# A change to a kernel

A Trainium2 kernel in raw Bass. Each change is traced through the code before it is run; then its result is given, and at the end why.

## The inputs

From the reference program:

~~~python
kernel_name = 'mk_perceiver_d1_seqx_r4_2d76fa'
~~~

The reference program's inputs, by name, type and shape:

~~~text
x: float32 [64, 32, 256]
ctx_1024: float32 [64, 257, 256]
L0_xattn_w_q: float32 [256, 1024]
L0_xattn_w_k: float32 [256, 1024]
L0_xattn_w_v: float32 [256, 1024]
L0_xattn_w_o: float32 [1024, 256]
L0_attn_Wq: float32 [256, 256]
L0_attn_Wk: float32 [256, 256]
L0_attn_Wv: float32 [256, 256]
L0_attn_Wo: float32 [256, 256]
L0_attn_bo: float32 [256]
L0_ffn_w_gate: float32 [704, 256]
L0_ffn_w_up: float32 [704, 256]
L0_ffn_w_down: float32 [256, 704]
~~~

## The kernel

This version passes the check below. Parts that the changes do not touch are left out, as marked.

~~~python
from contextlib import ExitStack
import concourse.bass as bass
from concourse import mybir
P = 128
ALU = mybir.AluOpType
ACT = mybir.ActivationFunctionType
F32 = mybir.dt.float32
U32 = mybir.dt.uint32
BF16 = mybir.dt.bfloat16
AX_X = mybir.AxisListType.X
LN_EPS = 1e-5
MASK_ADD = -10000.0
# ... lines 13 to 20 left out
class Chain:
    def __init__(self, eng, sem, per_tile):
        self.eng, self.sem, self.per_tile = eng, sem, per_tile
    def begin(self, tile):
        self.base, self.n = tile * self.per_tile, 0
    def __call__(self, ins):
        self.n += 1
        assert self.n <= self.per_tile
        ins.then_inc(self.sem, 1)
        self.eng.wait_ge(self.sem, self.base + self.n)
    def later(self, ins):
        self.n += 1
        ins.then_inc(self.sem, 1)
    def sync(self):
        self.eng.wait_ge(self.sem, self.base + self.n)
    def end(self):
        assert self.n == self.per_tile, (self.n, self.per_tile)
def perceiver_layer(nc, x, ctx_1024, xw_q, xw_k, xw_v, xw_o, sw_q, sw_k, sw_v, sw_o, sb_o,
                    w_gate, w_up, w_down, out):
    B, SQ, D = x.shape
    SK = ctx_1024.shape[1]
    XI = xw_q.shape[1]
    F = w_gate.shape[0]
    H = 16
    XD, SD = XI // H, D // H
    N = B * SQ
    T = N // P
    BT = P // SQ
    KD = D // P
    XP = XI // P
    FC = -(-F // P)
    FR = F - (FC - 1) * P
    NB, FB = D // QBLK, F // QBLK
# ... lines 54 to 56 left out
    HT = P // SD
    with ExitStack() as ctx:
        def sb(name, shape, dt=F32):
            return ctx.enter_context(nc.sbuf_tensor(name, shape, dt))
# ... lines 61 to 70 stand in the diff
        ident = sb("ident", [P, P])
        xwq = sb("xwq", [P, KD, XI])
        xwk = sb("xwk", [P, KD, XI])
        xwv = sb("xwv", [P, KD, XI])
        xwo = sb("xwo", [P, XP, D])
        swq, swk, swv, swo = (sb(n, [P, KD, D]) for n in ("swq", "swk", "swv", "swo"))
        bo_rows = sb("bo_rows", [P, D])
        wgT = sb("wgT", [P, KD, F])
        wuT = sb("wuT", [P, KD, F])
        wdT = sb("wdT", [P, FC, D])
        neg_half = sb("neg_half", [P, T])
        key_mask = sb("key_mask", [P, SK])
# ... lines 83 to 88 stand in the diff
        NS = T - 1 - W0
        WB = -(-NBLK // NS)
        WS = WB * QBLK
        w_raw = sb("w_raw", [P, NS * WS])
        w_cur, w_pow, w_xn = sb("w_cur", [P, WS]), sb("w_pow", [P, WS]), sb("w_xn", [P, WS])
        w_amax, w_scale, w_inv = sb("w_amax", [P, WB]), sb("w_scale", [P, WB]), sb("w_inv", [P, WB])
        s_dw, s_wq = sem("weight_steps"), sem("weight_slice_quantised")
        needs_all_keys = sb("needs_all_keys", [P, 1], mybir.dt.int32)
        n_stats, n_mv, n_ve, n_rstd = sb("n_stats", [P, T, 6]), sb("n_mv", [P, T, 2]), sb("n_ve", [P, T]), \
            sb("n_rstd", [P, T])
        n_shift = sb("n_shift", [P, T])
        a_v = sb("a_v", [P, H, SD + 1])
        f_hqT = sb("f_hqT", [P, FC, P])
        s_load, s_known = sem("later_weights_loaded"), sem("needs_all_keys_known")
        s_clear = sem("pads_cleared")
# ... lines 104 to 111 left out
        for at, dst in ((w_gate_at, wgT), (w_up_at, wuT)):
# ... lines 113 to 124 left out
        def statistics(part, step):
# ... lines 126 to 129 left out
            nc.vector.tensor_scalar(n_ve[:, t0:t1], n_mv[:, t0:t1, 1], LN_EPS, None, ALU.add).then_inc(s_n_ve, 1)
# ... lines 131 to 151 left out
        def cross_attention():
            with ExitStack() as st1:
                def psb(name, shape, dt=F32):
                    return st1.enter_context(nc.sbuf_tensor("x_" + name, shape, dt))
# ... lines 156 to 191 left out
                s_s, s_sh, s_e, s_p = sem("scores"), sem("shifted"), sem("exp_ready"), sem("probsT_ready")
# ... lines 193 to 199 left out
                s_fin = sem("bound_steps")
# ... lines 201 to 203 left out
                def sp_program(sp):
# ... lines 205 to 210 left out
                    def load_weight(dst, w, done):
                        sp.dma_start(dst[:], w.rearrange("(c p) n -> p c n", p=P)).then_inc(done, 16)
# ... lines 213 to 224 left out
                    for at, w in ((w_gate_at, w_gate), (w_up_at, w_up)):
                        dst = w_raw[:, at:at + FC * D].rearrange("p (c d) -> p c d", c=FC)
                        sp.dma_start(dst[:, 0:FC - 1, :],
                                     w[0:(FC - 1) * P, :].rearrange("(c p) d -> p c d", p=P)).then_inc(s_w, 16)
                        sp.dma_start(dst[0:FR, FC - 1, :], w[(FC - 1) * P:F, :]).then_inc(s_w, 16)
                    sp.dma_start(w_raw[:, w_down_at:w_down_at + KD * F].rearrange("p (c f) -> p c f", c=KD),
                                 w_down.rearrange("(c p) f -> p c f", p=P)).then_inc(s_w, 16)
                    for dst, w in ((swq, sw_q), (swk, sw_k), (swv, sw_v), (swo, sw_o)):
                        sp.dma_start(dst[:], w.rearrange("(c p) n -> p c n", p=P)).then_inc(s_load, 16)
# ... lines 234 to 238 left out
                def pool_program(pool):
                    def masks():
# ... lines 241 to 243 left out
                        for g in range(HG):
                            rows = slice(g * SQ, (g + 1) * SQ)
# ... lines 246 to 250 left out
                        pool.sem_inc(s_const_ready, 1)
                    def blanks():
# ... lines 253 to 260 left out
                        nc.gpsimd.memset(wdT[:, FC - 1, :], 0.0).then_inc(s_clear, 1)
                        nc.gpsimd.memset(a_v[:], 1.0).then_inc(s_clear, 1)
                        nc.gpsimd.memset(f_hqT[:], 0.0).then_inc(s_clear, 1)
                        nc.gpsimd.memset(key_copies[:], 0.0)
                        step(nc.gpsimd.memset(causal_rows[:], 0.0))
                        step(nc.gpsimd.affine_select(out=causal_rows[0:SQ], in_=causal_rows[0:SQ],
                                                     compare_op=ALU.is_ge, fill=NEG_HUGE, base=0,
                                                     pattern=[[0, BT], [1, SQ]], channel_multiplier=-1))
                        step(nc.gpsimd.affine_select(out=key_copies[:], in_=key_copies[:],
                                                     compare_op=ALU.not_equal, fill=1.0, base=0,
                                                     pattern=[[0, H], [1, SQ]], channel_multiplier=-1))
                        step(nc.gpsimd.affine_select(out=head_rows[:], in_=head_rows[:], compare_op=ALU.is_ge,
# ... lines 273 to 278 stand in the diff
                    nc.gpsimd.affine_select(out=ident[:], in_=ident[:], compare_op=ALU.not_equal, fill=1.0,
                                            base=0, pattern=[[-1, P]], channel_multiplier=1)
                    step(nc.gpsimd.memset(neg_half[:], -0.5))
                    for part, (t0, t1) in enumerate(PARTS):
# ... lines 283 to 291 left out
                def pe_program(pe):
# ... lines 293 to 318 left out
                    def scores(t):
                        pe.wait_ge(s_qc, t + 1)
                        pe.wait_ge(s_kc, t + 1)
                        pe.wait_ge(s_kca, t + 1)
                        for j in range(XP):
                            for b in range(BT):
                                last = nc.tensor.matmul(bank[0][b * SQ:(b + 1) * SQ, j * 2 * SQ:(j + 1) * 2 * SQ],
                                                        qT[:, j, b * SQ:(b + 1) * SQ],
                                                        kb[:, j, b].rearrange("p h k -> p (h k)"),
                                                        start=True, stop=True, tile_position=(0, b * SQ))
                        last.then_inc(s_s, 1)
                    def project_v(t, last_o):
                        if last_o is not None:
                            pe.wait_ge(s_oc, last_o)
                        for half in range(2):
                            for k in range(KD):
                                last = nc.tensor.matmul(bank45[:, half, :], xcT[:, KD + k, :],
                                                        xwv[:, k, half * 512:(half + 1) * 512],
                                                        start=(k == 0), stop=(k == KD - 1))
                        last.then_inc(s_v, 1)
                    def weigh(t, spread):
# ... lines 340 to 344 left out
                        for h in range(H):
                            j, half = h // 2, (h % 2) * XD
                            for b in range(BT):
                                rows = slice(b * SQ, (b + 1) * SQ)
# ... lines 349 to 352 left out
                    def output(t):
                        pe.wait_ge(s_oc, t + 1)
                        for j in range(XP):
                            last = nc.tensor.matmul(bank67[:, 0, 0:D], oT[:, j].rearrange("p b q -> p (b q)"),
                                                    xwo[:, j, :], start=(j == 0), stop=(j == XP - 1))
                        last.then_inc(s_y, 1)
# ... lines 359 to 409 left out
                def act_program(act):
                    def turned(src):
                        return src.rearrange("p (k n) -> p k n", n=P)
                    def copy_xc(t):
                        act.wait_ge(s_t, t + 1)
                        nc.scalar.copy(xcT[:], turned(bank[1][:])).then_inc(s_tc, 1)
                    def copy_q(t):
                        act.wait_ge(s_q, t + 1)
                        act.wait_ge(s_qu, t + 1)
                        nc.scalar.copy(qT[:].rearrange("p (a j) n -> p a (j n)", a=2), bank67[:]).then_inc(s_qc, 1)
# ... lines 420 to 422 left out
                    def copy_v(t):
                        act.wait_ge(s_v, t + 1)
                        nc.scalar.copy(v[:].rearrange("p (a n) -> p a n", a=2), bank45[:]).then_inc(s_vc, 1)
# ... lines 426 to 433 left out
                    def spread_k(t):
                        act.wait_ge(s_k, t + 1)
                        for i in range(2):
                            rows = slice(i * XD, (i + 1) * XD)
# ... lines 438 to 440 left out
                    act.wait_ge(s_c[0], 16 * BT)
# ... lines 442 to 446 left out
                    act.wait_ge(s_c[1], 16 * BT)
# ... lines 448 to 459 left out
                    act.wait_ge(s_c[2], 16 * BT)
# ... lines 461 to 474 left out
                    act.wait_ge(s_clear, 3)
                    for n, (parts, rows, width, dst) in enumerate(groups):
                        act.wait_ge(s_wt, n + 1)
                        nc.scalar.copy(dst, wt_bank[n % len(wt_bank)][0:rows, 0:width]).then_inc(s_wtc, 1)
                def dve_program(dve):
                    def tile_of(buf, t):
                        return buf[:, bass.ds(t, 1), :].rearrange("p o d -> p (o d)")
                    def normalise(t):
                        nc.vector.tensor_scalar(xn[:], tile_of(xall, t), mv[:, bass.ds(t, 1), 0:1].rearrange(
                            "p o e -> p (o e)"), rstd[:, bass.ds(t, 1)], ALU.subtract, ALU.mult).then_inc(s_xn, 1)
                    def spread_k(t):
                        dve.wait_ge(s_k, t + 1)
                        for i in range(2):
                            rows = slice(i * XD, (i + 1) * XD)
# ... lines 489 to 491 left out
                    def softmax_shift(t):
# ... lines 493 to 498 left out
                        nc.vector.tensor_tensor(pr[:], pr[:], pm[:].unsqueeze(2).to_broadcast([P, H, SQ]),
                                                ALU.subtract).then_inc(s_sh, 1)
# ... lines 501 to 522 left out
                    def add_residual(t):
                        dve.wait_ge(s_y, t + 1)
                        nc.vector.tensor_tensor(tile_of(xall, t), bank67[:, 0, 0:D], tile_of(xall, t),
                                                ALU.add).then_inc(s_x1, 1)
# ... lines 527 to 530 left out
                    def row_statistics(part):
# ... lines 532 to 540 left out
                        dve.sem_inc(s_ve, 1)
# ... lines 542 to 565 left out
                    dve.sem_inc(s_x1, 1)
                    dve.sem_inc(s_qu, 1)
# ... lines 568 to 582 left out
                    nc.vector.tensor_copy(reach[:], bank[1][:, 0:XP]).then_inc(s_colc, 1)
# ... lines 584 to 597 left out
                    step.begin(T - 1)
                    softmax_shift(T - 1)
                    softmax_divide(T - 1)
                    turn_probs()
# ... lines 602 to 611 stand in the diff
                    n_step.begin(0)
                    dve.wait_ge(s_n_st, T - 1)
                    statistics(0, n_step)
                    add_residual(T - 1)
                    dve.wait_ge(s_hb, 1)
                    fin(nc.vector.tensor_reduce(tops[0:XP, 1:2], bank[0][0:XP, 0:2], AX_X, ALU.max))
                    dve.sem_inc(s_tops, 1)
# ... lines 619 to 629 left out
                    dve.sem_inc(s_known, 1)
# ... lines 631 to 634 left out
        def all_keys():
            with ExitStack() as st1:
                def psb(name, shape, dt=F32):
                    return st1.enter_context(nc.sbuf_tensor("g_" + name, shape, dt))
# ... lines 639 to 658 left out
                sc = psb("scores", [P, 2, SK])
# ... lines 660 to 693 left out
                def sp_program(sp):
                    with failed(sp):
                        sp.dma_start(xall[:], x_dram).then_inc(s_xl, 16)
                        sp.sem_inc(s_yd, 16)
# ... lines 698 to 715 left out
                def pe_program(pe):
                    with failed(pe):
# ... lines 718 to 726 left out
                        pe.sem_inc(s_ct, 1)
                        with pe.Fori(0, B) as b:
# ... lines 729 to 761 left out
                            def scores(g):
                                for r in range(HG):
                                    h = g * HG + r
                                    last = nc.tensor.matmul(bank[1 + g % 2][r * SQ:(r + 1) * SQ, 0:SK], qz[:, h, :],
                                                            kT[:, h // 2, :], start=True, stop=True,
                                                            tile_position=(0, r * SQ))
                                last.then_inc(s_s, 1)
# ... lines 769 to 795 left out
                def act_program(act):
                    with failed(act):
# ... lines 798 to 802 left out
                        act.sem_inc(s_kvc, 1)
                        act.sem_inc(s_yc, 1)
                        with act.Fori(0, B) as b:
                            act.wait_ge(s_ct, b + 2)
                            nc.scalar.copy(ctxT[:], keys[:, :, 0:SK]).then_inc(s_cc, 1)
                            for n in range(NKV):
                                act.wait_ge(s_kv, b * NKV + n + 1)
                                if n < XP:
                                    nc.scalar.copy(kT[:, n, :], bank45[:, n % 2, 0:SK]).then_inc(s_kvc, 1)
                                else:
                                    c, half = divmod(n - XP, 2)
                                    m = crows(c)
                                    nc.scalar.copy(v[0:m, c, half * VH:(half + 1) * VH],
                                                   bank45[0:m, n % 2, 0:VH]).then_inc(s_kvc, 1)
# ... lines 817 to 831 left out
                            nc.scalar.copy(y[:], bank67[0:SQ, 1, 0:D]).then_inc(s_yc, 1)
                        act.wait_ge(s_n_shift, 3)
                def dve_program(dve):
                    with failed(dve):
# ... lines 836 to 844 left out
                        nc.vector.tensor_scalar(ve[:], mv[:, :, 1], LN_EPS, None, ALU.add).then_inc(s_ve, 1)
                        dve.wait_ge(s_rstd, 1)
                        for t in range(T):
                            if t >= 2:
                                dve.wait_ge(s_xt, t - 1)
                            nc.vector.tensor_scalar(xn[:, t % 2, :], xall[:, t, :], mv[:, t, 0:1], rstd[:, t:t + 1],
                                                    ALU.subtract, ALU.mult).then_inc(s_xn, 1)
# ... lines 852 to 855 left out
                        with dve.Fori(0, B) as b:
                            step.begin(b)
                            dve.wait_ge(s_q, b + 1)
                            for half in range(2):
                                rows = slice(half * XD, (half + 1) * XD)
                                nc.vector.tensor_copy(
                                    qz[rows, :, :].rearrange("p (j o) q -> p o j q", o=2)[:, half],
                                    bank[0][rows, 0:XP * SQ].rearrange("p (j q) -> p j q", j=XP)).then_inc(s_qc, 1)
                            for g in range(G):
# ... lines 865 to 874 left out
                                dve.sem_inc(s_p, 1)
                            step.end()
                        dve.wait_ge(s_yl, 16)
                        nc.vector.tensor_tensor(xall[:].rearrange("p t d -> p (t d)"),
                                                xall[:].rearrange("p t d -> p (t d)"),
                                                xnT[:].rearrange("p k n -> p (k n)"), ALU.add).then_inc(s_x1, 1)
# ... lines 881 to 885 left out
                        n_step = Chain(dve, s_n, 1)
# ... lines 887 to 890 left out
        def rest():
            with ExitStack() as st2:
                def psb(name, shape, dt=F32):
                    return st2.enter_context(nc.sbuf_tensor(name, shape, dt))
# ... lines 895 to 901 stand in the diff
                a_inv = psb("a_inv", [P, H])
                a_o = psb("a_o", [P, D])
                a_oT = psb("a_oT", [P, KD, P])
                a_res = psb("a_res", [P, D])
                f_stats, f_mv, f_ve, f_rstd = psb("f_stats", [P, 6]), psb("f_mv", [P, 2]), psb("f_ve", [P, 1]), \
                    psb("f_rstd", [P, 1])
                f_xn = psb("f_xn", [P, D])
                f_grid_x = psb("f_grid_x", [P, D])
                f_amax_x, f_scale_x, f_inv_x = psb("f_amax_x", [P, NB]), psb("f_scale_x", [P, NB]), psb("f_inv_x", [P, NB])
                f_grid = psb("f_grid", [P, F])
                f_amax, f_scale, f_inv = psb("f_amax", [P, FB]), psb("f_scale", [P, FB]), psb("f_inv", [P, FB])
                f_xq = psb("f_xq", [P, D])
                f_xqT = psb("f_xqT", [P, KD, P])
                f_th = psb("f_tanh", [P, F])
# ... lines 916 to 919 left out
                s_a = sem("a_dve_steps")
# ... lines 921 to 923 left out
                s_a_qk, s_a_qc, s_a_kb = sem("a_qk_projected"), sem("a_qT_ready"), sem("a_kblocks_ready")
                s_a_v, s_a_vc = sem("a_v_projected"), sem("a_v_ready")
                s_a_s, s_a_sh, s_a_e = sem("a_scores"), sem("a_shifted"), sem("a_exp_ready")
                s_a_st, s_a_begun = sem("a_exp_turned"), sem("a_values_begun")
                s_a_o, s_a_oc = sem("a_out"), sem("a_out_ready")
# ... lines 929 to 935 left out
                s_f_xq, s_f_xt, s_f_xc = sem("f_xq_ready"), sem("f_xq_turned"), sem("f_xqT_ready")
                s_f_g, s_f_u, s_f_th, s_f_h = sem("f_gate"), sem("f_up"), sem("f_tanh_ready"), sem("f_hidden_ready")
                s_f_hq, s_f_ht, s_f_hc = sem("f_hq_ready"), sem("f_hq_turned"), sem("f_hqT_ready")
                s_f_d, s_f_out, s_stored = sem("f_down"), sem("f_out_ready"), sem("out_stored")
                A_STEPS, X_STEPS, F_STEPS = 2, 1 + 2 + 1 + 3 + 2, 2 + 3 + 2
                def steps(eng, step):
                    for t in range(-1, 3):
                        step(t, True, t >= 0, t >= 1, t >= 2, False)
                    with eng.Fori(3, T - 1) as t:
# ... lines 945 to 952 stand in the diff
                        sp.wait_ge(s_f_out, t + 2)
                        sp.dma_start(out_dram[:, bass.ds(t, 1), :].rearrange("p o d -> p (o d)"),
                                     f_out[:]).then_inc(s_stored, 16)
                    sp.wait_ge(s_stored, 16 * T + 16)
                def pool_program(pool):
                    def root(ve, rstd, ready, done, t):
                        pool.wait_ge(ready, t + 1)
                        nc.gpsimd.tensor_tensor(rstd[:], ve[:], neg_half[:, 0:1], ALU.pow).then_inc(done, 1)
                    def rescale_x(t):
                        pool.wait_ge(s_f_xr, t + 1)
                        if not (isinstance(t, int) and t == 0):
                            pool.wait_ge(s_f_xt, t)
                        nc.gpsimd.tensor_tensor(f_xq[:].rearrange("p (n e) -> p n e", e=QBLK),
                                                f_xn[:].rearrange("p (n e) -> p n e", e=QBLK),
                                                f_scale_x[:].unsqueeze(2).to_broadcast([P, NB, QBLK]),
                                                ALU.mult).then_inc(s_f_xq, 1)
                    def residual(t):
                        pool.wait_ge(s_x2, t + 1)
                        nc.gpsimd.tensor_tensor(a_res[:], xall[:, bass.ds(t, 1), :].rearrange("p o d -> p (o d)"),
                                                bo_rows[:], ALU.add).then_inc(s_a_res, 1)
                    def step(t, project, attend, norm, gate, down):
                        if norm:
                            root(f_ve, f_rstd, s_f_ve, s_f_rstd, t - 1)
                        if attend:
                            residual(t)
                        if norm:
                            rescale_x(t - 1)
# ... lines 980 to 996 stand in the diff
                            pe.wait_ge(s_a_sh, shifted)
                        if turned is not None:
                            pe.wait_ge(s_n_xc, turned)
                        pe.wait_ge(s_f_hq, t + 1)
                        for c in range(FC):
                            m = P if c < FC - 1 else FR
                            last = nc.tensor.transpose(h_bank[c // 4][0:m, (c % 4) * P:(c % 4 + 1) * P],
                                                       f_hq[:, c * P:c * P + m], ident[:])
                        last.then_inc(s_f_ht, 1)
                    def turn_xn(t):
                        pe.wait_ge(s_n_xn, t + 1)
                        for k in range(KD):
                            last = nc.tensor.transpose(bank[0][:, k * P:(k + 1) * P], n_xn[:, k * P:(k + 1) * P],
                                                       ident[:])
                        last.then_inc(s_n_xt, 1)
                    def down_product(t, gated):
                        pe.wait_ge(s_f_hc, t + 1)
                        pe.wait_ge(s_f_out, t + 1)
                        if gated is not None:
                            pe.wait_ge(s_f_h, gated)
                        for c in range(FC):
# ... lines 1018 to 1040 stand in the diff
                                                            w[:, k, c0:c1], start=(k == 0), stop=(k == KD - 1))
                            last.then_inc(done, 1)
                    def values(t):
                        pe.wait_ge(s_x2, t + 1)
# ... lines 1045 to 1069 stand in the diff
                        pe.wait_ge(s_a_oc, t + 1)
                        for k in range(KD):
# ... lines 1072 to 1104 stand in the diff
                    steps(pe, step)
                def act_program(act):
                    def turned(src, n):
                        return src.rearrange("p (k n) -> p k n", n=P)[:, 0:n, :]
                    def copy_h(t):
                        act.wait_ge(s_f_ht, t + 1)
                        nc.scalar.copy(f_hqT[0:FR, FC - 1, :], h_bank[1][0:FR, (FC - 5) * P:(FC - 4) * P])
                        if FC > 5:
                            nc.scalar.copy(f_hqT[:, 4:FC - 1, :], turned(h_bank[1], FC - 5))
                        nc.scalar.copy(f_hqT[:, 0:4, :], turned(h_bank[0][:, :], 4)).then_inc(s_f_hc, 1)
                    def normalise_n(t):
# ... lines 1116 to 1120 left out
                        nc.scalar.activation(n_xn[:], xall[:, bass.ds(t, 1), :].rearrange("p o d -> p (o d)"),
                                             ACT.Identity, bias=n_shift[:, bass.ds(t, 1)],
                                             scale=n_rstd[:, bass.ds(t, 1)]).then_inc(s_n_xn, 1)
                    def copy_xn(t):
                        act.wait_ge(s_n_xt, t + 1)
                        nc.scalar.copy(n_xnT[:], turned(bank[0][:, :], KD)).then_inc(s_n_xc, 1)
                    def exp(t):
                        act.wait_ge(s_a_sh, t + 1)
# ... lines 1129 to 1153 stand in the diff
                        nc.scalar.copy(a_oT[:], turned(bank[0][:, :], KD)).then_inc(s_a_otc, 1)
                    def step(t, project, attend, norm, gate, down):
                        if project:
                            normalise_n(t + 1)
                        if gate:
                            copy_xq(t - 2)
                        if gate and not attend:
# ... lines 1161 to 1163 left out
                        if attend:
# ... lines 1165 to 1180 left out
                def dve_program(dve):
                    dve.sem_inc(s_x2, 1)
                    dve.sem_inc(s_f_out, 1)
                    a_step = Chain(dve, s_a, A_STEPS)
                    x_step = Chain(dve, s_fx, X_STEPS)
                    f_step = Chain(dve, s_f, F_STEPS)
# ... lines 1187 to 1190 left out
                    def add_out(t):
                        dve.wait_ge(s_f_d, t + 1)
                        dve.wait_ge(s_stored, 16 * t + 16)
                        nc.vector.tensor_tensor(f_out[:], down_bank, tile_of(t), ALU.add).then_inc(s_f_out, 1)
                    def step(t, project, attend, norm, gate, down):
# ... lines 1196 to 1203 stand in the diff
                            dve.wait_ge(s_a_res, t)
# ... lines 1205 to 1212 stand in the diff
                            x_step(nc.vector.bn_stats(f_stats[:], tile_of(t - 1)))
                            dve.sem_inc(s_f_st, 1)
                            x_step(nc.vector.bn_aggr(f_mv[:], f_stats[:]))
                            nc.vector.tensor_scalar(f_ve[:], f_mv[:, 1:2], LN_EPS, None, ALU.add).then_inc(s_f_ve, 1)
                        if attend:
                            dve.wait_ge(s_a_e, t + 1)
                            nc.vector.transpose(a_sT[:], a_s[:]).then_inc(s_a_st, 1)
                        if norm:
                            if gate:
                                dve.wait_ge(s_f_xq, t - 1)
                            dve.wait_ge(s_f_rstd, t)
                            x_step(nc.vector.tensor_scalar(f_xn[:], tile_of(t - 1), f_mv[:, 0:1], f_rstd[:],
                                                           ALU.subtract, ALU.mult))
                            xv = blocks(f_xn[:])
                            block_scales(nc, x_step, xv, f_amax_x[:], f_scale_x[:], f_inv_x[:])
                            in_units(nc, xv, f_inv_x[:], NB, xv, s_f_xs)
                        if gate:
                            f_step.begin(t - 2)
# ... lines 1231 to 1237 stand in the diff
                        if gate:
                            f_step.sync()
                            dve.wait_ge(s_f_u, t - 1)
                            f_step.later(nc.vector.scalar_tensor_tensor(
                                out=f_h[:], in0=f_h[:], scalar=0.5,
                                in1=bank67[:].rearrange("p a n -> p (a n)")[:, 0:F], op0=ALU.mult, op1=ALU.mult))
                        if norm:
                            from_grid(nc, x_step, f_xn[:], f_grid_x[:])
                        if gate:
                            f_step.sync()
                            dve.sem_inc(s_f_h, 1)
                            f_step.later(nc.vector.tensor_reduce(f_amax[:], blocks(f_h[:]), AX_X, ALU.max,
                                                                 apply_absolute_value=True))
                        if norm:
                            x_step.sync()
                            dve.sem_inc(s_f_xr, 1)
# ... lines 1254 to 1259 left out
                        if attend:
# ... lines 1261 to 1263 left out
                            nc.vector.tensor_tensor(a_o[:].rearrange("p (h d) -> p h d", h=H), heads[:, :, 0:SD],
                                                    a_inv[:].unsqueeze(2).to_broadcast([P, H, SD]),
                                                    ALU.mult).then_inc(s_a_oc, 1)
# ... lines 1267 to 1304 left out
    step(nc.vector.tensor_reduce(amax, w, AX_X, ALU.max, apply_absolute_value=True))
# ... lines 1306 to 1318 left out
    step.later(nc.vector.scalar_tensor_tensor(out=xn, in0=xn, scalar=BELOW_ONE, in1=p2, op0=ALU.mult, op1=ALU.add))
# ... lines 1320 to 1322 left out
def in_units(nc, w, inv, nb, out, done):
    nc.vector.scalar_tensor_tensor(out=out, in0=w, scalar=BELOW_ONE,
                                   in1=inv.unsqueeze(2).to_broadcast([P, nb, QBLK]),
                                   op0=ALU.mult, op1=ALU.mult).then_inc(done, 1)
def to_grid(nc, step, xn, square):
    step.later(nc.vector.scalar_tensor_tensor(out=xn, in0=square, scalar=GRID_BASE, in1=xn,
                                              op0=ALU.add, op1=ALU.subtract))
def from_grid(nc, step, xn, square):
    step.sync()
    step.later(nc.vector.scalar_tensor_tensor(out=xn, in0=square, scalar=GRID_BASE, in1=xn,
                                              op0=ALU.add, op1=ALU.subtract))
def rescale(nc, step, xn, scale, nb, out, done):
    step.sync()
    nc.vector.tensor_tensor(out, xn, scale.unsqueeze(2).to_broadcast([P, nb, QBLK]), ALU.mult).then_inc(done, 1)
# ... lines 1337 to 1363 left out
~~~

## The check

Each version is built for the chip and then run in the instruction-level simulator with its race detector on. The run must end, and the outputs must be finite and agree with the reference within bounds. A version can fail by a data race, a semaphore race, a deadlock, NaN or inf, wrong values, a read of memory that it has not written, or a refusal by the build. The simulator fills memory that was never written with NaN and refuses most reads of bytes that still belong to an earlier tile. The race detector takes semaphore waits and drains, with what follows from them, as order. Queue order serves between TensorE's matmuls and transposes, except in the row-tile case below; on another engine it does not order a compute instruction's write after an earlier compute instruction's read, whatever the distance. It also counts as data races, when nothing orders them, two engines on one PSUM bank and 32-partition quadrant, reads included; two matmuls from different row tiles of one tiling mode into one bank and quadrant; and two Pool instructions in which different Q7 cores both read or both write the same 16 partitions, the cores being counted from each operand's start partition. A wait on an engine's compute instruction covers its earlier compute instructions. Most reads of SBUF or PSUM bytes last written under another tensor's name are refused, padding included.

## Change 1, to the kernel above

~~~diff
--- before.py
+++ after.py
@@ -61,10 +61,10 @@
         def sem(name):
             return ctx.enter_context(nc.semaphore(name))
         bank = [ctx.enter_context(nc.psum_tensor(f"bank{i}", [P, 512], F32)) for i in range(2)]
-        bank2345 = ctx.enter_context(nc.psum_tensor("bank2345", [P, 4, 512], F32))
-        bank += [bank2345[:, 0, :], bank2345[:, 1, :]]
-        bank45 = bank2345[:, 2:4, :]
-        bank67 = ctx.enter_context(nc.psum_tensor("bank67", [P, 2, 512], F32))
+        bank234567 = ctx.enter_context(nc.psum_tensor("bank234567", [P, 6, 512], F32))
+        bank += [bank234567[:, 0, :], bank234567[:, 1, :]]
+        bank2345 = bank234567[:, 0:4, :]
+        bank45, bank67 = bank234567[:, 2:4, :], bank234567[:, 4:6, :]
         x_dram = x.rearrange("b s d -> (b s) d").rearrange("(t p) d -> p t d", p=P)
         out_dram = out.rearrange("b s d -> (b s) d").rearrange("(t p) d -> p t d", p=P)
         y_scratch = nc.dram_tensor("y_scratch", (N, D), F32, kind="Internal").ap()
@@ -83,6 +83,7 @@
         causal_rows = sb("causal_rows", [P, BT, SQ], BF16)
         key_copies = sb("key_copies", [P, H, SQ], BF16)
         head_rows = sb("head_rows", [P, HT])
+        odd_rows = sb("odd_rows", [P, 2])
         xall = sb("xall", [P, T, D])
         NBLK = 2 * FC * NB + KD * FB
         W0 = 2
@@ -273,6 +274,7 @@
                                                      fill=0.0, base=0, pattern=[[-SD, HT]], channel_multiplier=1))
                         step(nc.gpsimd.affine_select(out=head_rows[:], in_=head_rows[:], compare_op=ALU.is_ge,
                                                      fill=0.0, base=SD - 1, pattern=[[SD, HT]], channel_multiplier=-1))
+                        pool.sem_inc(s_clear, 1)
                     step = Chain(pool, s_const, 8 + HG + 2 + 2 - 1)
                     step.begin(0)
                     step(nc.gpsimd.memset(ident[:], 0.0))
@@ -602,10 +604,13 @@
                     add_residual(T - 2)
                     watch_queries(T - 1)
                     step.end()
-                    fin = Chain(dve, s_fin, 5)
+                    fin = Chain(dve, s_fin, 6)
                     fin.begin(0)
                     fin(nc.vector.tensor_tensor(reach[:], reach[:], q_top[:], ALU.mult))
                     dve.sem_inc(s_reach, 1)
+                    dve.wait_ge(s_clear, 4)
+                    fin(nc.vector.tensor_reduce(odd_rows[:], head_rows[:].rearrange("p (a i) -> p i a", i=2), AX_X,
+                                                ALU.add))
                     watch_context(T - 1)
                     take_stats(T - 2)
                     n_step = Chain(dve, s_n, 2)
@@ -895,7 +900,7 @@
                 n_xn = psb("n_xn", [P, D])
                 n_xnT = psb("n_xnT", [P, KD, P])
                 a_qT = psb("a_qT", [P, KD, P])
-                a_kb = psb("a_kblocks", [P, KD, BT, HT, SQ])
+                a_kb = psb("a_kblocks", [P, KD, BT, 2, SQ])
                 a_s = psb("a_s", [P, H, SQ])
                 a_sT = psb("a_sT", [P, H, SQ])
                 a_m = psb("a_m", [P, H])
@@ -945,8 +950,14 @@
                         step(t, True, True, True, True, True)
                     for t in range(T - 1, T + 3):
                         step(t, False, t < T, t <= T, t <= T + 1, True)
-                h_bank = (bank[2], bank[0][:, 2 * P:])
-                down_bank = bank45[:, 1, 2 * P:2 * P + D]
+                RG = P // 32
+                HW = KD * 2 * SQ
+                gate_bank, up_bank = bank234567[:, 0:2, :], bank67
+                h_bank = (bank45[:, 0, :], bank[0][:, 2 * P:])
+                qk_bank = bank45[:, 1, :]
+                xq_bank = down_bank = gate_bank[:, 1, 2 * P:2 * P + D]
+                v_bank = bank[1][:, 0:D]
+                score_heads = [8 * j + 2 * r + i for r in range(RG) for j in range(KD) for i in range(2)]
                 def sp_program(sp):
                     sp.sem_inc(s_stored, 16)
                     with sp.Fori(0, T) as t:
@@ -980,17 +991,24 @@
                     pool.wait_ge(s_load, 16 * 5)
                     steps(pool, step)
                 def pe_program(pe):
-                    def scores(t):
-                        nc.tensor.matmul(bank[2][:], causal_rows[:].rearrange("p b q -> p (b q)"),
-                                         key_copies[:].rearrange("p h k -> p (h k)"), start=True, stop=False)
+                    def scores(t, consumed):
+                        if consumed is not None:
+                            pe.wait_ge(s_f_h, consumed)
                         pe.wait_ge(s_a_kb, t + 1)
                         pe.wait_ge(s_a_qc, t + 1)
+                        for r in range(RG):
+                            nc.tensor.matmul(bank234567[:, 2 + r, 0:HW], causal_rows[:].rearrange("p b q -> p (b q)"),
+                                             key_copies[:, 0:HW // SQ].rearrange("p h k -> p (h k)"),
+                                             start=True, stop=False)
                         for j in range(KD):
-                            for b in range(BT):
-                                last = nc.tensor.matmul(bank[2][b * SQ:(b + 1) * SQ, j * HT * SQ:(j + 1) * HT * SQ],
-                                                        a_qT[:, j, b * SQ:(b + 1) * SQ],
-                                                        a_kb[:, j, b].rearrange("p h k -> p (h k)"),
-                                                        start=False, stop=(j == KD - 1), tile_position=(0, b * SQ))
+                            for r in range(RG):
+                                rows = slice(r * 32, (r + 1) * 32)
+                                for b in range(BT):
+                                    last = nc.tensor.matmul(
+                                        bank234567[b * SQ:(b + 1) * SQ, 2 + r, j * 2 * SQ:(j + 1) * 2 * SQ],
+                                        a_qT[rows, j, b * SQ:(b + 1) * SQ],
+                                        a_kb[rows, j, b].rearrange("p h k -> p (h k)"),
+                                        start=False, stop=(j == KD - 1), tile_position=(r * 32, b * SQ))
                         last.then_inc(s_a_s, 1)
                     def turn_h(t, shifted, turned):
                         if shifted is not None:
@@ -1018,23 +1036,25 @@
                             last = nc.tensor.matmul(down_bank, f_hqT[:, c, :], wdT[:, c, :],
                                                     start=(c == 0), stop=(c == FC - 1))
                         last.then_inc(s_f_d, 1)
-                    def turn_xq(t, projected):
-                        if projected:
-                            pe.wait_ge(s_a_vc, t + 3)
-                        else:
+                    def turn_xq(t, added):
+                        if not (isinstance(t, int) and t == 0):
                             pe.wait_ge(s_f_h, t)
+                        if added is not None:
+                            pe.wait_ge(s_f_out, added)
                         pe.wait_ge(s_f_xq, t + 1)
                         for k in range(KD):
-                            last = nc.tensor.transpose(bank67[:, 1, k * P:(k + 1) * P], f_xq[:, k * P:(k + 1) * P],
+                            last = nc.tensor.transpose(xq_bank[:, k * P:(k + 1) * P], f_xq[:, k * P:(k + 1) * P],
                                                        ident[:])
                         last.then_inc(s_f_xt, 1)
-                    def gate_up(t, added):
+                    def gate_up(t, added, shifted):
                         pe.wait_ge(s_f_xc, t + 1)
                         if not (isinstance(t, int) and t == 0):
                             pe.wait_ge(s_f_h, t)
                         if added is not None:
                             pe.wait_ge(s_f_out, added)
-                        for w, dst, done in ((wgT, bank45, s_f_g), (wuT, bank67, s_f_u)):
+                        for w, dst, done in ((wgT, gate_bank, s_f_g), (wuT, up_bank, s_f_u)):
+                            if w is wuT and shifted is not None:
+                                pe.wait_ge(s_a_sh, shifted)
                             for k in range(KD):
                                 for c0, c1 in ((0, 512), (512, F)):
                                     last = nc.tensor.matmul(dst[:, c0 // 512, 0:c1 - c0], f_xqT[:, k, :],
@@ -1045,25 +1065,27 @@
                         pe.wait_ge(s_a_vc, t + 1)
                         pe.wait_ge(s_a_st, t + 1)
                         pe.sem_inc(s_a_begun, 1)
-                        for h in range(H):
+                        for n, h in enumerate(score_heads):
                             for b in range(BT):
                                 rows = slice(b * SQ, (b + 1) * SQ)
                                 last = nc.tensor.matmul(bank[1][rows, h * (SD + 1):(h + 1) * (SD + 1)],
-                                                        a_sT[rows, h, :], a_v[rows, h, :], start=True, stop=True,
+                                                        a_sT[rows, n, :], a_v[rows, h, :], start=True, stop=True,
                                                         tile_position=(b * SQ, b * SQ))
                         last.then_inc(s_a_o, 1)
-                    def project_qk(t):
+                    def project_qk(t, shifted):
+                        if shifted is not None:
+                            pe.wait_ge(s_a_sh, shifted)
                         pe.wait_ge(s_n_xc, t + 1)
                         for c, (w, j) in enumerate(((swq, 0), (swq, 1), (swk, 0), (swk, 1))):
                             for k in range(KD):
-                                last = nc.tensor.matmul(bank[3][:, c * P:(c + 1) * P], w[:, k, j * P:(j + 1) * P],
+                                last = nc.tensor.matmul(qk_bank[:, c * P:(c + 1) * P], w[:, k, j * P:(j + 1) * P],
                                                         n_xnT[:, k, :], start=(k == 0), stop=(k == KD - 1))
                         last.then_inc(s_a_qk, 1)
-                    def project_v(t, hidden):
-                        if hidden is not None:
-                            pe.wait_ge(s_f_h, hidden)
+                    def project_v(t, weighed):
+                        if weighed is not None:
+                            pe.wait_ge(s_a_oc, weighed)
                         for k in range(KD):
-                            last = nc.tensor.matmul(bank67[:, 1, D:2 * D], n_xnT[:, k, :], swv[:, k, :],
+                            last = nc.tensor.matmul(v_bank, n_xnT[:, k, :], swv[:, k, :],
                                                     start=(k == 0), stop=(k == KD - 1))
                         last.then_inc(s_a_v, 1)
                     def turn_o(t):
@@ -1072,33 +1094,35 @@
                             last = nc.tensor.transpose(bank[0][:, k * P:(k + 1) * P], a_o[:, k * P:(k + 1) * P],
                                                        ident[:])
                         last.then_inc(s_a_ot, 1)
-                    def output(t):
+                    def output(t, copied):
                         pe.wait_ge(s_a_otc, t + 1)
+                        if copied is not None:
+                            pe.wait_ge(s_a_vc, copied)
                         for k in range(KD):
                             last = nc.tensor.matmul(bank[1][:, 0:D], a_oT[:, k, :], swo[:, k, :],
                                                     start=(k == 0), stop=(k == KD - 1))
                         last.then_inc(s_a_y, 1)
                     def step(t, project, attend, norm, gate, down):
                         if attend:
-                            scores(t)
+                            scores(t, t - 2 if down else None)
                         if gate:
-                            turn_xq(t - 2, attend)
+                            turn_xq(t - 2, t - 2 if down else None)
                         if norm:
-                            output(t - 1)
+                            output(t - 1, t + 1 if attend else None)
                         if project:
                             turn_xn(t + 1)
                         if gate:
-                            gate_up(t - 2, t - 2 if down else None)
+                            gate_up(t - 2, t - 2 if down else None, t + 1 if attend else None)
                         if down:
                             turn_h(t - 3, t + 1 if attend else None, t + 2 if project else None)
                         if project:
-                            project_qk(t + 1)
+                            project_qk(t + 1, t + 1 if attend else None)
                         if attend:
                             values(t)
                         if down:
                             down_product(t - 3, t - 1 if gate else None)
                         if project:
-                            project_v(t + 1, t - 1 if gate else None)
+                            project_v(t + 1, t + 1 if attend else None)
                         if attend:
                             turn_o(t)
                     pe.wait_ge(s_load, 16 * 5)
@@ -1129,25 +1153,25 @@
                         nc.scalar.activation(a_s[:], a_s[:], ACT.Exp).then_inc(s_a_e, 1)
                     def copy_xq(t):
                         act.wait_ge(s_f_xt, t + 1)
-                        nc.scalar.copy(f_xqT[:], turned(bank67[:, 1, :], KD)).then_inc(s_f_xc, 1)
+                        nc.scalar.copy(f_xqT[:], turned(xq_bank, KD)).then_inc(s_f_xc, 1)
                     def tanh(t):
                         act.wait_ge(s_f_g, t + 1)
-                        nc.scalar.activation(f_th[:], bank45[:].rearrange("p a n -> p (a n)")[:, 0:F], ACT.Tanh,
+                        nc.scalar.activation(f_th[:], gate_bank[:].rearrange("p a n -> p (a n)")[:, 0:F], ACT.Tanh,
                                              scale=0.5).then_inc(s_f_th, 1)
                     def grid(scaled, out, ready, done, t):
                         act.wait_ge(ready, t + 1)
                         nc.scalar.activation(out, scaled, ACT.Square, scale=GRID_SLOPE).then_inc(done, 1)
                     def copy_qk(t):
                         act.wait_ge(s_a_qk, t + 1)
-                        nc.scalar.mul(a_qT[:], turned(bank[3][:, :], KD), D ** -0.5).then_inc(s_a_qc, 1)
-                        for h in range(HT):
+                        nc.scalar.mul(a_qT[:], turned(qk_bank, KD), D ** -0.5).then_inc(s_a_qc, 1)
+                        for i in range(2):
                             last = nc.scalar.activation(
-                                a_kb[:, :, :, h, :], bank[3][:, KD * P:].rearrange("p (j b k) -> p j b k", j=KD, b=BT),
-                                ACT.Copy, scale=head_rows[:, h:h + 1])
+                                a_kb[:, :, :, i, :], qk_bank[:, KD * P:].rearrange("p (j b k) -> p j b k", j=KD, b=BT),
+                                ACT.Copy, scale=odd_rows[:, i:i + 1])
                         last.then_inc(s_a_kb, 1)
                     def copy_v(t):
                         act.wait_ge(s_a_v, t + 1)
-                        nc.scalar.copy(a_v[:, :, 0:SD], bank67[:, 1, D:2 * D].rearrange("p (h d) -> p h d", h=H))\
+                        nc.scalar.copy(a_v[:, :, 0:SD], v_bank.rearrange("p (h d) -> p h d", h=H))\
                             .then_inc(s_a_vc, 1)
                     def copy_oT(t):
                         act.wait_ge(s_a_ot, t + 1)
@@ -1196,8 +1220,9 @@
                         if attend:
                             a_step.begin(t)
                             dve.wait_ge(s_a_s, t + 1)
-                            a_scores = bank[2][:].rearrange("p (h k) -> p h k", h=H)
-                            a_step.later(nc.vector.tensor_reduce(a_m[:], a_scores, AX_X, ALU.max))
+                            a_scores = bank234567[:, 2:2 + RG, 0:HW].rearrange("p r (n k) -> p r n k", k=SQ)
+                            a_step.later(nc.vector.tensor_reduce(a_m[:].rearrange("p (r n) -> p r n", r=RG), a_scores,
+                                                                 AX_X, ALU.max))
                         if norm:
                             x_step.begin(t - 1)
                             dve.wait_ge(s_a_y, t)
@@ -1205,8 +1230,10 @@
                             x_step.later(nc.vector.tensor_tensor(tile_of(t - 1), bank[1][:, 0:D], a_res[:], ALU.add))
                         if attend:
                             a_step.sync()
-                            nc.vector.tensor_tensor(a_s[:], a_scores, a_m[:].unsqueeze(2).to_broadcast([P, H, SQ]),
-                                                    ALU.subtract).then_inc(s_a_sh, 1)
+                            nc.vector.tensor_tensor(
+                                a_s[:].rearrange("p (r n) k -> p r n k", r=RG), a_scores,
+                                a_m[:].rearrange("p (r n) -> p r n", r=RG).unsqueeze(3).to_broadcast(
+                                    [P, RG, H // RG, SQ]), ALU.subtract).then_inc(s_a_sh, 1)
                         if norm:
                             x_step.sync()
                             dve.sem_inc(s_x2, 1)
@@ -1231,7 +1258,7 @@
                             dve.wait_ge(s_f_th, t - 1)
                             f_step.later(nc.vector.scalar_tensor_tensor(
                                 out=f_h[:], in0=f_th[:], scalar=1.0,
-                                in1=bank45[:].rearrange("p a n -> p (a n)")[:, 0:F], op0=ALU.add, op1=ALU.mult))
+                                in1=gate_bank[:].rearrange("p a n -> p (a n)")[:, 0:F], op0=ALU.add, op1=ALU.mult))
                         if norm:
                             dve.wait_ge(s_f_xg, t)
                             to_grid(nc, x_step, f_xn[:], f_grid_x[:])
~~~

### Trace

1. The diff in order.
 - Banks 2 to 7 become one tensor `bank234567`; `bank[2]`, `bank[3]`, `bank2345`, `bank45` and `bank67` are views.
 - `odd_rows` [P,2] is new in SBUF.
 - Pool adds a fourth `s_clear` increment.
 - `fin` grows to 6 steps and gains a reduce of `head_rows`.
 - `a_kb` shrinks from HT to 2 in its head dimension.
 - Bank aliases: gate 2-3, up 6-7, h_bank 4 and half of 0, qk 5, xq and down in 3 (columns 256:512), v in bank 1.
 - `scores` uses four row tiles into banks 4-7.
 - `turn_xq`, `gate_up`, `project_qk`, `project_v` and `output` get new waits.
 - `values` reads by `score_heads`.
 - ACT and DVE operands follow the new places.

2. Sizes. The two 512 halves give XI=1024. `bank67[:, 1, D:2 * D]` with the old `KD*HT*SQ` columns fits D=256, KD=2, SD=16, HT=8, SQ=32, BT=4. h_bank with half a bank allows FC up to 6, so F is at most 768. HW=128 and RG=4. The gate uses at most 256 columns of bank 3, and xq/down begins at 256, so they are disjoint. PSUM holds 1+1+6 = 8 banks. SBUF: `a_kb` loses 6 KiB per partition and `odd_rows` adds 8 bytes.

3. Head arithmetic. `odd_rows[p,i]` sums head_rows[p,2a+i] over a, so it is 1 where (p//16)%2 = i. Row group r holds local heads 2r and 2r+1, hence global head 8j+2r+i. Bank 4+r holds columns (j,i,k). `score_heads` runs r, then j, then i, the same order as `a_s` "(r n)" with n=2j+i. The 32x32 transpose keeps block n, and `values` pairs `a_sT[rows, n, :]` with `a_v[rows, h, :]` and writes columns of h. For r=3, j=1, i=1: n=15, h=15. For r=1, j=0, i=0: n=4, h=2. These agree.

4. The mask matmul writes all 128 columns of each bank with start=True, from `key_copies[:, 0:4]`, four copies of the same diagonal. The tiled matmuls then accumulate on bits set in all four quadrants, and no later start in that bank intervenes. Is there a row-tile clash? Bank 4+r and quadrant b receive only row tile r in the 32x32 mode; the mask uses the full array, another mode. The check names different row tiles of one tiling mode, which these are not. Order between the mask and tile r rests on the TensorE queue; the Trainium skill says MATMULs complete in program order. This is the newest kind of access.

5. Who sets `odd_rows`? DVE waits `s_clear` >= 4. Three memsets give 3; the fourth increment comes after `step(...)`, whose wait covers the memsets and the last `head_rows` select. ACT's wait for 3 therefore still means all three memsets, because the fourth increment cannot come before them. `fin` now counts 6 with one added call. ACT reads `odd_rows` in copy_qk after s_a_qk, which follows n_xn, which needs the statistics that DVE issues after `fin` has waited. The place where Pool calls `blanks` is left out; nothing printed places it behind this DVE step.

6. Banks 4-7 before scores(t).
 - Bank 4 held h of t-4, and down_product(t-4) waited for `s_f_hc` in the step before.
 - Bank 5 held qk(t), and `s_a_kb` >= t+1 now stands before the mask.
 - Banks 6-7 held up(t-3), whose DVE read ends before `s_f_h` reaches t-2, the value waited for. At t=3 this is 1, from hidden 0 in step 2. At t=2 no gate has run.
 - Earlier scores(t-1): project_qk(t) waited `s_a_sh` >= t.

7. After scores(t): up in 6-7 waits `s_a_sh` >= t+1, turn_h in bank 4 waits the same, and so does project_qk in bank 5. For t=T nothing attends, and step T-1 already waited for T. That DVE increment needs output(t-1), which PE issues before gate_up, so no cycle arises.

8. Bank 3. turn_xq(t-2) waits `s_f_h` >= t-2 (gate read and tanh of t-3 done) and `s_f_out` >= t-2. With the initial 1, add_out(t-4) brings it to t-2: at t=4 the value is 2, from add_out(0); at t=3 the value 1 is the initial one. gate_up waits for copy_xq through `s_f_xc`. down_product(t-3) waits `s_f_h` >= t-1, after this step's gate reads. In step T+2, turn_h waits `s_f_hq` = T, which follows the last hidden product. All three uses are separated.

9. Bank 1 through step t. output(t-1) waits `s_a_vc` >= t+1, so v(t) is copied. DVE reads y and raises `s_x2` to t+1, for which values(t) waits. project_v(t+1) waits `s_a_oc` >= t+1, after the heads are read. At t=-1 it waits for nothing; at t=0 the value is 1. At t=T no v is pending and turn_o(T-1) has waited for the heads. copy_v(t+1) overwrites `a_v` only after `s_a_v`, behind values(t).

10. Can the moved wait in project_v deadlock? turn_o directly after it already waits for the same value. A cycle would need ACT to hold copy_v(t+1) ahead of something DVE needs before `s_a_oc`. Those ACT lines (1165-1180) and DVE lines (1254-1259) are left out. The printed DVE waits before that point are `s_f_th`, `s_f_u`, `s_f_xg`, `s_f_rstd` and `s_a_e`, whose PE work precedes project_v. No printed line closes a cycle.

11. Waits for output: `s_a_vc` >= t+1 was formerly awaited in turn_xq at nearly the same place, so it demands nothing later. Bank 0 keeps its waits: `s_n_xc` before turn_h, `s_f_hc` before the next turn_xn, and `s_a_otc` before reuse.

12. Operand legality. The DVE score operands have three free dimensions (4,4,32), with in1 broadcast over k. The mean-free max output is [P,4,4]. The two tensor inputs are one PSUM and one SBUF. Tiled operands start at 0/32/64/96. The views support `[:]` and rearrange as `bank45` did. ACT writes both i of `a_kb`, so it is complete before PE reads it.

13. Weighing: values agree, each bank reuse has a wait with the right number, and the fourth `s_clear` increment is ordered. The riskiest access is the four-row-tile accumulation over the full-array mask, closed by one row tile per bank in `bank234567[b * SQ:..., 2 + r, ...]`. The residue is the hidden ACT/DVE order around copy_v. The forecast is a pass.

Verdict before the run: it passes the check (chance of passing: 79 in 100).

### Result

The version passed the check.

## Why change 1 passed

A near version failed with a data race:

~~~text
PsumBankConflict: PSUM bank conflict (core 0): PE WRITE(bank234567) and the earlier DVE READ(bank234567) both use PSUM bank 5, partitions 0-31, and nothing orders them: the earlier instruction is DVE instruction #454 and engine PE is only synchronized with DVE instructions through #452.
Prior Instruction I-3057 : DVE TensorTensor wait:S[a_dve_steps]>=1 out=[dt.float32@a_s_set:[[512, 128], [1, 512]]] in=[dt.float32@bank234567_set+1024:[[3072, 128], [512, 4], [1, 128]], dt.float32@a_m_set:[[16, 128], [1, 16], [0, 32]]] op=AluOpType.subtract  update:S[a_shifted]++1
[cut]
~~~

From that version to this one:

~~~diff
--- before.py
+++ after.py
@@ -1073,5 +1073,7 @@
                                                         tile_position=(b * SQ, b * SQ))
                         last.then_inc(s_a_o, 1)
-                    def project_qk(t):
+                    def project_qk(t, shifted):
+                        if shifted is not None:
+                            pe.wait_ge(s_a_sh, shifted)
                         pe.wait_ge(s_n_xc, t + 1)
                         for c, (w, j) in enumerate(((swq, 0), (swq, 1), (swk, 0), (swk, 1))):
@@ -1115,5 +1117,5 @@
                             turn_h(t - 3, t + 1 if attend else None, t + 2 if project else None)
                         if project:
-                            project_qk(t + 1)
+                            project_qk(t + 1, t + 1 if attend else None)
                         if attend:
                             values(t)
~~~

The easiest place to break is bank 5. The change moves the q/k projection to `qk_bank = bank45[:, 1, :]` and also spreads the scores over banks 4 to 7. Before the change, scores used `bank[2]` and q/k used `bank[3]`, so separate banks protected them.

The near version lacks `pe.wait_ge(s_a_sh, shifted)` in `project_qk`. Its message names I-3057, the DVE subtract that reads four banks from element 1024. That read waits for `a_dve_steps` >= 1, and with `A_STEPS` = 2 this is t=0. The message cuts off the PE instruction; it is likely `project_qk(1)`. At t=0 there is no `gate_up` or `turn_h`, whose waits on `s_a_sh` start at t=2 and t=3. `s_n_xc` comes from ACT and does not follow the subtract. PE was synchronised with DVE only through #452, and the read is #454.

The added wait asks for `s_a_sh` >= t+1, so 1 at t=0 and 2 at t=1. The subtract itself carries `then_inc(s_a_sh, 1)`. From t=2 `gate_up` already waits for the same value.

The deciding rule is that two engines on one PSUM bank and quadrant must be ordered, reads included. It stands in the check and the message, and the Trainium skill's page "PSUM — Partial Sum Buffer" states it for the chip.

The trace in hindsight. The forecast was right. Step 7 decided it: project_qk in bank 5 waits `s_a_sh` >= t+1. It did not note that at t=0 and t=1 this is the only such wait, and step 13 ranked another access as riskiest.

Step 10 is false in "The printed DVE waits before that point are": `s_a_s`, `s_a_y`, `s_a_res` and `s_f_xq` are printed there too.

Step 11 is false in "was formerly awaited in turn_xq" for t=1. `turn_xq` runs only from t=2, so `output(0)` gains a wait for `s_a_vc` >= 2.

Steps 5 and 10 rested on left-out lines. The simulator pass settles both doubts there, the `blanks` order and a possible deadlock, and step 4's mask under row tiles for the checker only.

To carry over. When a change puts one stage's output into a PSUM bank that another engine still reads for a different stage, check the first loop trips separately. Waits inside optional stages such as `gate_up` and `turn_h` are absent there.
